# A change to a kernel

A Trainium2 kernel in Tile for eight cores. Each change is traced through the code before it is run; then its result is given, and at the end why.

## The inputs

From the reference program:

~~~python
kernel_name = 'mk_xattn_ffn_d1_seqx_r4_e00080'
~~~

The reference program's inputs, by name, type and shape, before any split over the cores:

~~~text
x: bfloat16 [16, 256, 512]
ctx_2048: bfloat16 [16, 256, 512]
L0_xattn_ssm_kernel: bfloat16 [32, 512]
L0_xattn_D: bfloat16 [32]
L0_ffn_gate_w: bfloat16 [512, 8]
L0_ffn_w_gate: bfloat16 [8, 512, 352]
L0_ffn_w_up: bfloat16 [8, 512, 352]
L0_ffn_w_down: bfloat16 [8, 352, 512]
L0_ffn_sw_gate: bfloat16 [512, 704]
L0_ffn_sw_up: bfloat16 [512, 704]
L0_ffn_sw_down: bfloat16 [704, 512]
~~~

## The kernel

This version passes the check below.

~~~python
import concourse.bass as bass
import concourse.tile as tile
from concourse import mybir
from concourse.libnrt import PhysicalAddress, get_dma_mask_from_physical, logical_to_physical_core_id
from concourse.masks import make_identity
BF = mybir.dt.bfloat16
F32 = mybir.dt.float32
I32 = mybir.dt.int32
U32 = mybir.dt.uint32
ACT = mybir.ActivationFunctionType
OP = mybir.AluOpType
AX = mybir.AxisListType
ET = mybir.EngineType
AXES = ("core_a", "core_b", "hbm")
EPS = 1e-5
def input_shard_spec():
    return {
        "x": (None, AXES, None),
        "ctx_2048": (None, AXES, None),
        "L0_xattn_ssm_kernel": (AXES, None),
        "L0_xattn_D": (AXES,),
    }
def with_ap(ap, dims, extra=0):
    return bass.AP(ap.tensor, ap.offset + extra, [list(ap.ap[0])] + [list(d) for d in dims])
def kernel(tc, ins, outs):
    nc = tc.nc
    x, ctx = ins["x"], ins["ctx_2048"]
    kern, Dv = ins["L0_xattn_ssm_kernel"], ins["L0_xattn_D"]
    gw = ins["L0_ffn_gate_w"]
    wg, wu, wd = ins["L0_ffn_w_gate"], ins["L0_ffn_w_up"], ins["L0_ffn_w_down"]
    sg, su, sd = ins["L0_ffn_sw_gate"], ins["L0_ffn_sw_up"], ins["L0_ffn_sw_down"]
    out = outs[0]
    import contextlib
    with contextlib.ExitStack() as es:
        P = es.enter_context(tc.sbuf_pool(name="persist", bufs=1))
        W = es.enter_context(tc.sbuf_pool(name="weights", bufs=1))
        dram = es.enter_context(tc.tile_pool(name="dram", bufs=1, space=bass.MemoryType.DRAM))
        C = 104
        xt = [P.tile([128, 512], BF, name=f"xt{h}") for h in range(4)]
        ct = [P.tile([128, 512], BF, name=f"ct{h}") for h in range(4)]
        kpad = dram.tile([4, 640], BF, name="kpad")
        zt = P.tile([4, 128], BF, name="zt")
        nc.vector.memset(zt[:], 0.0)
        H = P.tile([128, 4, 512], BF, name="H")
        dcol = P.tile([128, 4], BF, name="dcol")
        def load(eng, dst, src, h):
            eng.dma_start(out=dst[h][:], in_=src[:, h * 8:(h + 1) * 8, :].rearrange("b j l -> j b l"))
        nc.sync.dma_start(out=kpad[:, 128:640], in_=kern[:, :])
        nc.scalar.dma_start(out=kpad[:, 0:128], in_=zt[:])
        k0 = kpad[0:1, 128:640]
        load(nc.sync, ct, ctx, 0)
        load(nc.sync, xt, x, 0)
        load(nc.sync, ct, ctx, 1)
        mhalf = P.tile([128, 1], F32, name="mhalf")
        nc.vector.memset(mhalf[:], -0.5)
        warm = P.tile([128, 1], F32, name="warm")
        nc.scalar.activation(out=warm[:], in_=mhalf[:], func=ACT.Silu)
        nc.scalar.dma_start(out=H[:, 0, :], in_=bass.AP(k0.tensor, k0.offset - 127, [[1, 128], [1, 512]]))
        nc.scalar.dma_start(out=H[:, 1:4, :], in_=bass.AP(k0.tensor, k0.offset + 640 - 127, [[1, 128], [640, 3], [1, 512]]))
        nc.sync.dma_start(out=dcol[:], in_=bass.AP(Dv[:].tensor, Dv[:].offset, [[0, 128], [1, 4]]))
        load(nc.sync, xt, x, 1)
        for h in (2, 3):
            load(nc.sync, ct, ctx, h)
            load(nc.sync, xt, x, h)
        ident = P.tile([128, 128], BF, name="ident")
        make_identity(nc, ident[:])
        anti = P.tile([128, 128], BF, name="anti")
        nc.gpsimd.memset(anti[:], 0.0)
        nc.gpsimd.affine_select(out=anti[:], in_=anti[:], pattern=[[1, 128]], compare_op=OP.not_equal,
                                fill=1.0, base=-127, channel_multiplier=1)
        dcolf = P.tile([128, 4], F32, name="dcolf")
        nc.vector.tensor_copy(dcolf[:], dcol[:])
        dd = P.tile([128, 4, 128], BF, name="dd")
        for h in range(4):
            nc.vector.tensor_scalar(out=dd[:, h, :], in0=ident[:], scalar1=dcolf[:, h:h + 1], scalar2=None, op0=OP.mult)
        gws = W.tile([128, 4, 8], BF, name="gws")
        nc.sync.dma_start(out=gws[:], in_=gw[:, :].rearrange("(k p) e -> p k e", p=128))
        sgw = W.tile([128, 4, 704], BF, name="sgw")
        suw = W.tile([128, 4, 704], BF, name="suw")
        sdw = W.tile([128, 6, 512], BF, name="sdw")
        nc.sync.dma_start(out=sgw[:], in_=sg[:, :].rearrange("(k p) f -> p k f", p=128))
        nc.sync.dma_start(out=suw[:], in_=su[:, :].rearrange("(k p) f -> p k f", p=128))
        nc.sync.dma_start(out=sdw[:, 0:5, :], in_=sd[0:640, :].rearrange("(k p) f -> p k f", p=128))
        nc.sync.dma_start(out=sdw[64:128, 5, :], in_=sd[640:704, :])
        wgs, wus, wds, wdt = [], [], [], []
        for c in range(4):
            a = W.tile([128, 2, 4, 352], BF, name=f"wg{c}")
            b = W.tile([128, 2, 4, 352], BF, name=f"wu{c}")
            d = W.tile([128, 2, 3, 512], BF, name=f"wd{c}")
            wdt.append(d)
            for i in range(2):
                e = 2 * c + i
                nc.sync.dma_start(out=a[:, i], in_=wg[e].rearrange("(k p) f -> p k f", p=128))
                nc.sync.dma_start(out=b[:, i], in_=wu[e].rearrange("(k p) f -> p k f", p=128))
                nc.sync.dma_start(out=d[:, i, 0:2, :], in_=wd[e][0:256, :].rearrange("(k p) f -> p k f", p=128))
                nc.sync.dma_start(out=d[32:128, i, 2, :], in_=wd[e][256:352, :])
                wgs.append(a[:, i]); wus.append(b[:, i]); wds.append(d[:, i])
        iotaf = P.tile([128, 256], F32, name="iotaf")
        nc.gpsimd.iota(iotaf[:], pattern=[[1, 256]], base=0, channel_multiplier=0, allow_small_or_imprecise_dtypes=True)
        iota0 = P.tile([128, 256], BF, name="iota0")
        nc.vector.tensor_copy(iota0[:], iotaf[:])
        iota1 = P.tile([128, C], BF, name="iota1")
        nc.vector.tensor_scalar(out=iota1[:], in0=iotaf[:, 0:C], scalar1=1.0, scalar2=None, op0=OP.add)
        pcol = P.tile([128, 1], F32, name="pcol")
        nc.gpsimd.iota(pcol[:], pattern=[[0, 1]], base=0, channel_multiplier=1, allow_small_or_imprecise_dtypes=True)
        ones = P.tile([128, 128], BF, name="ones")
        nc.vector.memset(ones[:], 1.0)
        tri = P.tile([128, 128], BF, name="tri")
        nc.gpsimd.affine_select(out=tri[:], in_=ones[:], pattern=[[1, 128]], compare_op=OP.is_gt,
                                fill=0.0, base=0, channel_multiplier=-1)
        io8 = P.tile([128, 2, 8], F32, name="io8")
        nc.gpsimd.iota(io8[:], pattern=[[0, 2], [1, 8]], base=0, channel_multiplier=0, allow_small_or_imprecise_dtypes=True)
        ebase = P.tile([128, 2, 8], F32, name="ebase")
        nc.vector.memset(ebase[:], 2.718281828459045)
        Rm = []
        for g in range(2):
            r = P.tile([128, 2, 8, 4], BF, name=f"Rm{g}")
            nc.vector.tensor_copy(r[:, :, :, 0:1].rearrange("p a b c -> p (a b c)"), pcol[:].to_broadcast([128, 16]))
            for h in range(2):
                nc.vector.memset(r[:, h, :, 1:2], 128.0 * h)
            Rm.append(r)
        stat = P.tile([128, 8, 6], F32, name="stat")
        mv = P.tile([128, 8, 2], F32, name="mv")
        ve = P.tile([128, 8, 1], F32, name="ve")
        rstd = P.tile([128, 8, 1], F32, name="rstd")
        def ln_a(i, src):
            nc.vector.bn_stats(out=stat[:, i, :], in_=src)
            nc.vector.bn_aggr(out=mv[:, i, :], in_=stat[:, i, :])
            nc.vector.tensor_scalar(out=ve[:, i, :], in0=mv[:, i, 1:2], scalar1=EPS, scalar2=None, op0=OP.add)
            nc.gpsimd.tensor_tensor(out=rstd[:, i, :], in0=ve[:, i, :], in1=mhalf[:], op=OP.pow)
        def ln_b(i, src, dst):
            nc.vector.tensor_scalar(out=dst, in0=src, scalar1=mv[:, i, 0:1], scalar2=rstd[:, i, :],
                                    op0=OP.subtract, op1=OP.mult)
        x2 = [P.tile([128, 512], F32, name=f"x2_{h}") for h in range(4)]
        xn = [P.tile([128, 512], BF, name=f"xn{h}") for h in range(4)]
        xnT = [P.tile([128, 4, 256], BF, name=f"xnT{g}") for g in range(2)]
        fin = [P.tile([128, 512], BF, name=f"fin{h}") for h in range(4)]
        comb = [P.tile([128, 2, 8], F32, name=f"comb{g}") for g in range(2)]
        combo = [P.tile([128, 2, 8], F32, name=f"combo{g}") for g in range(2)]
        posm = [P.tile([128, 2, 8], F32, name=f"posm{g}") for g in range(2)]
        flag = P.tile([128, 2], F32, name="flag")
        flagi = P.tile([128, 1], I32, name="flagi")
        ps = es.enter_context(tc.psum_pool(name="ps", bufs=6))
        pacc = es.enter_context(tc.psum_pool(name="pacc", bufs=2))
        F = es.enter_context(tc.sbuf_pool(name="ffn", bufs=2))
        aes = contextlib.ExitStack()
        A = aes.enter_context(tc.sbuf_pool(name="att", bufs=2))
        def lo6(m):
            return 64 if m == 5 else 0
        def lo3(m):
            return 0
        def bank(name="bank"):
            return ps.tile([128, 512], F32, name="bank", tag="bank")
        def bankT():
            return ps.tile([128, 1024], BF, name="bankT", tag="bank")
        G = [P.tile([128, 512], BF, name=f"G{h}") for h in range(4)]
        kTs, qTs, kvs, Ys = {}, {}, {}, {}
        def toep(h):
            gp = bank()
            nc.tensor.matmul(gp[:, 0:128], lhsT=ident[:], rhs=dd[:, h, :], start=True, stop=False)
            nc.tensor.matmul(gp[:, 0:128], lhsT=anti[:], rhs=H[:, h, 0:128], start=False, stop=True)
            nc.tensor.matmul(gp[:, 128:512], lhsT=anti[:], rhs=H[:, h, 128:512], start=True, stop=True)
            nc.scalar.copy(out=G[h][:], in_=gp[:])
        def wrapT(src, dst):
            tp = bankT()[:, 0:512].rearrange("p (l a b) -> p l a b", l=4, a=8)
            for l in range(4):
                nc.tensor.transpose(tp[:, l].rearrange("p a b -> p (a b)"), src[:, l * 128:(l + 1) * 128], ident[:])
            nc.scalar.copy(out=dst[:, :, 0:8, :], in_=tp)
            nc.vector.tensor_copy(dst[:, :, 8:12, :], dst[:, :, 0:4, :])
        qn = {}
        def tk(h):
            kTs[h] = A.tile([128, 4, 12, 16], BF, name="kT", bufs=4)
            wrapT(ct[h][:], kTs[h])
        def qa(h):
            ln_a(h, xt[h][:])
        def qb(h):
            qn[h] = A.tile([128, 512], BF, name="q")
            ln_b(h, xt[h][:], qn[h][:])
        def tq(h):
            qTs[h] = A.tile([128, 4, 12, 16], BF, name="qT", bufs=4)
            wrapT(qn[h][:], qTs[h])
        def kvf(h):
            kv = kvs[h] = A.tile([128, 4, 5, 128], BF, name="kv")
            kb = kTs[h][:]
            nc.vector.tensor_tensor(
                out=kv[:], in0=with_ap(kb, [[192, 4], [0, 5], [1, 128]]),
                in1=with_ap(kb, [[192, 4], [16, 5], [1, 128]]), op=OP.mult)
        def conv(h):
            kv = kvs[h]
            Y = Ys[h] = A.tile([128, 4, 5, 128], BF, name="Y")
            B = bank()
            Bv = B[:].rearrange("p (l f) -> p l f", l=4)
            for lt in range(4):
                Aps = bank()
                for mt in range(lt + 1):
                    d = lt - mt
                    lw = G[h][:, d * 128:(d + 1) * 128]
                    nc.tensor.matmul(Aps[:], lhsT=lw, rhs=kv[:, mt, 0:4, :], start=(mt == 0), stop=(mt == lt))
                    nc.tensor.matmul(Bv[:, lt, 0:64], lhsT=lw, rhs=kv[:, mt, 4, 0:64], start=(mt == 0), stop=(mt == lt))
                nc.scalar.copy(out=Y[:, lt, 0:4, :].rearrange("p a b -> p (a b)"), in_=Aps[:])
            nc.scalar.copy(out=Y[:, :, 4, 0:64], in_=Bv[:, :, 0:64])
        Zs, Os = {}, {}
        def z(h):
            qT, Y = qTs[h], Ys[h]
            Zp = A.tile([128, 4, 5, 128], BF, name="Zp")
            nc.vector.tensor_tensor(out=Zp[:, :, 0:4, :], in0=with_ap(qT[:], [[192, 4], [16, 4], [1, 128]]), in1=Y[:, :, 0:4, :], op=OP.mult)
            nc.vector.tensor_tensor(out=Zp[:, :, 4, :].rearrange("p l (r f) -> p l r f", r=2),
                                    in0=with_ap(qT[:], [[192, 4], [64, 2], [1, 64]], extra=64),
                                    in1=with_ap(Y[:], [[640, 4], [0, 2], [1, 64]], extra=512), op=OP.mult)
            Zn = A.tile([128, 4, 3, 8, 16], BF, name="Zn")
            Yv = Y[:].rearrange("p l d (j b) -> p l d j b", b=16)
            for d in (1, 2, 3):
                nc.vector.tensor_tensor(out=Zn[:, :, d - 1, d:8, :], in0=qT[:, :, 0:8 - d, :], in1=Yv[:, :, d, 0:8 - d, :], op=OP.mult)
                nc.vector.tensor_tensor(out=Zn[:, :, d - 1, 0:d, :], in0=qT[:, :, 8 - d:8, :], in1=Yv[:, :, d, 8 - d:8, :], op=OP.mult)
            Zs[h] = (Zp, Zn)
        def o(h):
            Zp, Zn = Zs[h]
            O = Os[h] = pacc.tile([128, 512], F32, name="acc")
            for lt in range(4):
                for e in range(8):
                    lw = Zp[:, lt, e, :] if e < 5 else Zn[:, lt, e - 5].rearrange("p a b -> p (a b)")
                    nc.tensor.matmul(O[:, lt * 128:(lt + 1) * 128], lhsT=lw, rhs=ident[:], start=(e == 0), stop=(e == 7))
        def fx(h):
            nc.vector.tensor_tensor(out=x2[h][:], in0=Os[h][:], in1=xt[h][:], op=OP.add)
            ln_a(4 + h, x2[h][:])
        def xnf(h):
            ln_b(4 + h, x2[h][:], xn[h][:])
        def xT(h):
            tp = bankT()[:, 0:512].rearrange("p (l a) -> p l a", l=4)
            for l in range(4):
                nc.tensor.transpose(tp[:, l], xn[h][:, l * 128:(l + 1) * 128], ident[:])
            nc.scalar.copy(out=xnT[h // 2][:, :, (h % 2) * 128:(h % 2 + 1) * 128], in_=tp)
        idw = {}
        Ss = {}
        R = [dict() for _ in range(2)]
        def logits(g):
            rp = R[g]["rp"] = bank()
            lg = rp[:, 0:16].rearrange("p (h e) -> p h e", h=2)
            for h in range(2):
                for k in range(4):
                    nc.tensor.matmul(lg[:, h, :], lhsT=xnT[g][:, k, h * 128:(h + 1) * 128], rhs=gws[:, k, :], start=(k == 0), stop=(k == 3))
            ls = F.tile([128, 2, 8], F32, name="ls")
            nc.vector.tensor_copy(ls[:], lg)
            mx = R[g]["mx"] = F.tile([128, 2, 8], F32, name="mx")
            mi = F.tile([128, 2, 8], U32, name="mi")
            for h in range(2):
                nc.vector.max(out=mx[:, h, :], in_=ls[:, h, :])
            ex = R[g]["ex"] = F.tile([128, 2, 8], F32, name="ex")
            nc.vector.tensor_tensor(out=ex[:], in0=mx[:], in1=mx[:, :, 0:1].to_broadcast([128, 2, 8]), op=OP.subtract)
            nc.gpsimd.tensor_tensor(out=ex[:], in0=ebase[:], in1=ex[:], op=OP.pow)
            for h in range(2):
                nc.vector.max_index(mi[:, h, :], mx[:, h, :], ls[:, h, :])
            mif = F.tile([128, 2, 2], F32, name="mif")
            nc.vector.tensor_copy(mif[:], mi[:, :, 0:2])
            ohs = R[g]["ohs"] = []
            for k in range(2):
                oh = F.tile([128, 2, 8], F32, name=f"oh{k}")
                nc.vector.tensor_tensor(out=oh[:], in0=io8[:], in1=mif[:, :, k:k + 1].to_broadcast([128, 2, 8]), op=OP.is_equal)
                ohs.append(oh)
            M = R[g]["M"] = F.tile([128, 2, 8], BF, name="M")
            nc.vector.tensor_tensor(out=M[:], in0=ohs[0][:], in1=ohs[1][:], op=OP.add)
        def ranks(g):
            rp, M = R[g]["rp"], R[g]["M"]
            rk = rp[:, 32:48].rearrange("p (h e) -> p h e", h=2)
            nc.tensor.matmul(rk[:, 0, :], lhsT=tri[:], rhs=M[:, 0, :], start=True, stop=True)
            nc.tensor.matmul(rk[:, 1, :], lhsT=ones[:], rhs=M[:, 0, :], start=True, stop=False)
            nc.tensor.matmul(rk[:, 1, :], lhsT=tri[:], rhs=M[:, 1, :], start=False, stop=True)
            nc.tensor.matmul(rp[:, 64:72], lhsT=ones[:], rhs=M[:, 0, :], start=True, stop=False)
            nc.tensor.matmul(rp[:, 64:72], lhsT=ones[:], rhs=M[:, 1, :], start=False, stop=True)
            nc.vector.scalar_tensor_tensor(out=posm[g][:], in0=rk, scalar=1.0, in1=M[:], op0=OP.add, op1=OP.mult)
            nc.vector.tensor_reduce(out=flag[:, g:g + 1], in_=rp[:, 64:72], op=OP.max, axis=AX.X)
            Ss[g] = F.tile([128, 2, 8, C], BF, name="S")
        def selS(g, e):
            for h in range(2):
                nc.vector.tensor_scalar(out=Ss[g][:, h, e, :], in0=iota1[:], scalar1=posm[g][:, h, e:e + 1], scalar2=None, op0=OP.is_equal)
        def soft(g):
            ex, ohs = R[g]["ex"], R[g]["ohs"]
            sm = F.tile([128, 2, 1], F32, name="sm")
            nc.vector.tensor_reduce(out=sm[:], in_=ex[:], op=OP.add, axis=AX.X)
            nc.vector.reciprocal(sm[:], sm[:])
            wk = F.tile([128, 2, 2], F32, name="wk")
            nc.vector.tensor_tensor(out=wk[:], in0=ex[:, :, 0:2], in1=sm[:].to_broadcast([128, 2, 2]), op=OP.mult)
            t0 = F.tile([128, 2, 8], F32, name="t0")
            nc.vector.tensor_tensor(out=comb[g][:], in0=ohs[0][:], in1=wk[:, :, 0:1].to_broadcast([128, 2, 8]), op=OP.mult)
            nc.vector.tensor_tensor(out=t0[:], in0=ohs[1][:], in1=wk[:, :, 1:2].to_broadcast([128, 2, 8]), op=OP.mult)
            nc.vector.tensor_tensor(out=comb[g][:], in0=comb[g][:], in1=t0[:], op=OP.add)
            c4 = comb[g][:].rearrange("p h (e o) -> p h e o", o=1)
            nc.vector.tensor_copy(Rm[g][:, :, :, 2:3], c4)
            nc.vector.tensor_tensor(out=Rm[g][:, :, :, 3:4], in0=c4, in1=Rm[g][:, :, :, 2:3], op=OP.subtract)
            nc.vector.scalar_tensor_tensor(out=combo[g][:], in0=posm[g][:], scalar=float(C), in1=comb[g][:], op0=OP.is_gt, op1=OP.mult)
        def ids(g):
            ip = bank()
            for e in range(8):
                for h in range(2):
                    nc.tensor.matmul(ip[0:C, e * 4:e * 4 + 4], lhsT=Ss[g][:, h, e, :], rhs=Rm[g][:, h, e, :], start=(h == 0), stop=(h == 1))
            idw[g] = F.tile([128, 8, 2], F32, name="idw")
            nc.vector.tensor_reduce(out=idw[g][0:C], in_=ip[0:C, 0:32].rearrange("p (e a b) -> p e a b", e=8, a=2), op=OP.add, axis=AX.X)
        acc = {}
        shT = {}
        def sg_(g, ms):
            if 0 in ms:
                shT[g] = F.tile([128, 6, 256], BF, name="shT", bufs=2)
            hT = shT[g]
            for m in ms:
                o = m * 128 if m < 5 else 576
                p = bank()
                for k in range(4):
                    nc.tensor.matmul(p[:, 0:256], lhsT=sgw[:, k, o:o + 128], rhs=xnT[g][:, k, :], start=(k == 0), stop=(k == 3))
                for k in range(4):
                    nc.tensor.matmul(p[:, 256:512], lhsT=suw[:, k, o:o + 128], rhs=xnT[g][:, k, :], start=(k == 0), stop=(k == 3))
                sl = F.tile([128, 256], BF, name="sl")
                nc.scalar.activation(out=sl[:], in_=p[:, 0:256], func=ACT.Silu)
                nc.vector.tensor_tensor(out=hT[:, m, :], in0=p[:, 256:512], in1=sl[:], op=OP.mult)
        def sd_(g, ts):
            for t in ts:
                a = acc[g, t] = pacc.tile([128, 512], F32, name="acc")
                for m in range(6):
                    nc.tensor.matmul(a[:], lhsT=shT[g][lo6(m):, m, t * 128:(t + 1) * 128], rhs=sdw[lo6(m):, m, :], start=(m == 0), stop=False)
        xgT, hTs, ys, STs = {}, {}, {}, {}
        def disp(g, e):
            p = bank()
            pv = p[:, 0:4 * C].rearrange("p (k c) -> p k c", k=4)
            for k in range(4):
                for h in range(2):
                    nc.tensor.matmul(pv[:, k, :], lhsT=xn[2 * g + h][:, k * 128:(k + 1) * 128], rhs=Ss[g][:, h, e, :], start=(h == 0), stop=(h == 1))
            xg = xgT[g, e] = F.tile([128, 4, C], BF, name="xg", bufs=3)
            nc.vector.tensor_copy(xg[:], pv)
        def selT(g, e):
            ST = STs[g, e] = F.tile([128, 256], BF, name="ST", bufs=3)
            nc.vector.tensor_scalar(out=ST[0:C], in0=iota0[0:C], scalar1=idw[g][0:C, e, 0:1], scalar2=None, op0=OP.is_equal)
        def gateup(g, e):
            pg, pu = bank(), bank()
            for (p, w) in ((pg, wgs[e]), (pu, wus[e])):
                for m in range(3):
                    o = m * 128 if m < 2 else 224
                    for k in range(4):
                        nc.tensor.matmul(p[:, m * C:(m + 1) * C], lhsT=w[:, k, o:o + 128], rhs=xgT[g, e][:, k, :], start=(k == 0), stop=(k == 3))
            sl = F.tile([128, 3 * C], BF, name="slr")
            nc.scalar.activation(out=sl[:], in_=pg[:, 0:3 * C], func=ACT.Silu)
            hT = hTs[g, e] = F.tile([128, 3, C], BF, name="hTr", bufs=3)
            nc.vector.tensor_tensor(out=hT[:].rearrange("p m c -> p (m c)"), in0=pu[:, 0:3 * C], in1=sl[:], op=OP.mult)
        def down(g, e):
            p = bank()
            for m in range(3):
                nc.tensor.matmul(p[0:C, :], lhsT=hTs[g, e][:, m, :], rhs=wds[e][:, m, :], start=(m == 0), stop=(m == 2))
            y = ys[g, e] = F.tile([128, 512], BF, name="y", bufs=3)
            nc.scalar.activation(out=y[0:C], in_=p[0:C, :], func=ACT.Copy, scale=idw[g][0:C, e, 1:2])
        def combine(g, e):
            for t in range(2):
                nc.tensor.matmul(acc[g, t][:], lhsT=STs[g, e][0:C, t * 128:(t + 1) * 128], rhs=ys[g, e][0:C, :], start=False, stop=(e == 7))
        def final(g):
            for t in range(2):
                h = 2 * g + t
                nc.vector.tensor_tensor(out=fin[h][:], in0=acc[g, t][:], in1=x2[h][:], op=OP.add)
        mg = tc.manual_schedule(engines={ET.PE, ET.DVE, ET.Activation, ET.Pool})
        mg.__enter__()
        tk(0); kvf(0); tk(1); qa(0); toep(0); toep(1); kvf(1); qb(0); qa(1); tk(2); tk(3)
        conv(0); tq(0); qb(1); qa(2); toep(2); tq(1)
        conv(1); qb(2); qa(3); z(0); toep(3); kvf(2); qb(3); tq(2); o(0)
        conv(2); fx(0); z(1); xnf(0); kvf(3); tq(3); o(1); xT(0)
        for c in range(4):
            nc.gpsimd.memset(wdt[c][0:32, :, 2, :], 0.0)
        conv(3); fx(1); z(2); xnf(1); xT(1); logits(0); o(2); fx(2)
        sg_(0, [0, 1, 2]); ranks(0); xnf(2); selS(0, 0); selS(0, 1); z(3)
        sg_(0, [3]); xT(2); o(3); fx(3); selS(0, 2); selS(0, 3); soft(0)
        sg_(0, [4, 5]); disp(0, 0); xnf(3); selS(0, 4); selS(0, 5); selS(0, 6); selS(0, 7)
        disp(0, 1); ids(0); xT(3); sd_(0, [0]); logits(1); gateup(0, 0); selT(0, 0); sd_(0, [1])
        ranks(1)
        nc.vector.tensor_tensor(out=flag[:, 0:1], in0=flag[:, 0:1], in1=flag[:, 1:2], op=OP.max)
        nc.vector.tensor_scalar(out=flagi[:], in0=flag[:, 0:1], scalar1=float(C) + 0.5, scalar2=None, op0=OP.is_gt)
        soft(1)
        def step(g, i, extra=None):
            if i + 2 < 8: disp(g, i + 2)
            if i + 1 < 8: gateup(g, i + 1)
            if i + 1 < 8: selT(g, i + 1)
            if extra: extra()
            if i < 8: down(g, i)
            if i >= 1: combine(g, i - 1)
        for i in range(6):
            step(0, i, lambda: selS(1, i))
            if i == 1:
                aes.close()
                RP = es.enter_context(tc.sbuf_pool(name="recvp", bufs=1))
                recv = [RP.tile([128, 8, 512], BF, name=f"recv{h}") for h in range(4)]
                for h in range(4):
                    nc.gpsimd.memset(recv[h][:], 0.0)
        rv = nc.values_load(flagi[0:1, 0:1], engines=(ET.PE, ET.Activation, ET.DVE), min_val=0, max_val=1)
        step(0, 6, lambda: (selS(1, 6), selS(1, 7), ids(1), disp(1, 0), sg_(1, [0])))
        sg_(1, [1]); down(0, 7); combine(0, 6); disp(1, 1); sg_(1, [2, 3]); combine(0, 7)
        with tc.If(rv > 0):
            for g in range(2):
                for e in range(8):
                    hT = F.tile([128, 3, 256], BF, name="ohT")
                    for m in range(3):
                        o = m * 128 if m < 2 else 224
                        p = bank()
                        for k in range(4):
                            nc.tensor.matmul(p[:, 0:256], lhsT=wgs[e][:, k, o:o + 128], rhs=xnT[g][:, k, :], start=(k == 0), stop=(k == 3))
                        for k in range(4):
                            nc.tensor.matmul(p[:, 256:512], lhsT=wus[e][:, k, o:o + 128], rhs=xnT[g][:, k, :], start=(k == 0), stop=(k == 3))
                        sl = F.tile([128, 256], BF, name="sl")
                        nc.scalar.activation(out=sl[:], in_=p[:, 0:256], func=ACT.Silu)
                        nc.vector.tensor_tensor(out=hT[:, m, :], in0=p[:, 256:512], in1=sl[:], op=OP.mult)
                    for t in range(2):
                        p = bank()
                        for m in range(3):
                            nc.tensor.matmul(p[:], lhsT=hT[:, m, t * 128:(t + 1) * 128], rhs=wds[e][:, m, :], start=(m == 0), stop=(m == 2))
                        nc.vector.scalar_tensor_tensor(out=x2[2 * g + t][:], in0=p[:], scalar=combo[g][:, t, e:e + 1], in1=x2[2 * g + t][:], op0=OP.mult, op1=OP.add)
        mg.__exit__(None, None, None)
        ov = out[:, :, :].rearrange("b (c h j) l -> c h j b l", c=8, h=4)
        def store(h):
            nc.sync.dma_start(out=ov[0, h], in_=fin[h][:])
            for c in range(1, 8):
                nc.sync.dma_start(out=ov[c, h], in_=recv[h][:, c, :])
        def exchange(cc, hs):
            for arm in tc.SwitchCoreId([ET.Pool]):
                rank = arm.logical % 8
                if rank == 0:
                    cc.wait_entry_barrier(synchronizes=[])
                    tot = sum(bin(get_dma_mask_from_physical(
                        logical_to_physical_core_id(arm.logical - rank + c, arm.node_id_4), arm.pa.phys)).count("1") for c in range(1, 8))
                    for h in hs:
                        cc.wait_inc(cc.sems[h], tot, acquire=[recv[h][:]])
                else:
                    dphys = logical_to_physical_core_id(arm.logical - rank, arm.node_id_4)
                    dpa = PhysicalAddress.from_phys(dphys)
                    mask = get_dma_mask_from_physical(arm.pa.phys, dphys)
                    for h in hs:
                        cc.remote_dma(recv[h][:, rank, :], fin[h][:], remote_sem=cc.sems[h],
                                      pid=dpa.pnc, routing_id=dpa.rid, dma_engine_mask=mask)
        eng = {ET.PE, ET.DVE, ET.Activation, ET.Pool}
        with tc.collective(replica_groups=[list(range(8))], shared_outs=[r[:] for r in recv], sems=4) as cc:
            with tc.manual_schedule(engines=eng):
                final(0); sg_(1, [4, 5]); gateup(1, 0); selT(1, 0); sd_(1, [0, 1])
            exchange(cc, [0, 1])
            with tc.manual_schedule(engines=eng):
                for i in range(7):
                    step(1, i)
                    if i == 0:
                        store(0); store(1)
                down(1, 7); combine(1, 6); combine(1, 7); final(1)
            exchange(cc, [2, 3])
            store(2); store(3)
~~~

## The check

Each version is built for the chip and then run in the instruction-level simulator with its race detector on. The run must end, and the outputs must be finite and agree with the reference within bounds. A version can fail by a data race, a semaphore race, a deadlock, NaN or inf, wrong values, a read of memory that it has not written, or a refusal by the build. The simulator fills memory that was never written with NaN and refuses most reads of bytes that still belong to an earlier tile. Tile gives a tile its slot at its first write; tiles of one tag take their slots in the order in which the code first writes them, while other ready work may be reordered; a deadlock over slots is found when the kernel is built.

## Change 1, to the kernel above

~~~diff
--- before.py
+++ after.py
@@ -71,7 +71,7 @@
         dcolf = P.tile([128, 4], F32, name="dcolf")
         nc.vector.tensor_copy(dcolf[:], dcol[:])
         dd = P.tile([128, 4, 128], BF, name="dd")
-        for h in range(4):
+        def mkdd(h):
             nc.vector.tensor_scalar(out=dd[:, h, :], in0=ident[:], scalar1=dcolf[:, h:h + 1], scalar2=None, op0=OP.mult)
         gws = W.tile([128, 4, 8], BF, name="gws")
         nc.sync.dma_start(out=gws[:], in_=gw[:, :].rearrange("(k p) e -> p k e", p=128))
@@ -98,9 +98,7 @@
         iotaf = P.tile([128, 256], F32, name="iotaf")
         nc.gpsimd.iota(iotaf[:], pattern=[[1, 256]], base=0, channel_multiplier=0, allow_small_or_imprecise_dtypes=True)
         iota0 = P.tile([128, 256], BF, name="iota0")
-        nc.vector.tensor_copy(iota0[:], iotaf[:])
         iota1 = P.tile([128, C], BF, name="iota1")
-        nc.vector.tensor_scalar(out=iota1[:], in0=iotaf[:, 0:C], scalar1=1.0, scalar2=None, op0=OP.add)
         pcol = P.tile([128, 1], F32, name="pcol")
         nc.gpsimd.iota(pcol[:], pattern=[[0, 1]], base=0, channel_multiplier=1, allow_small_or_imprecise_dtypes=True)
         ones = P.tile([128, 128], BF, name="ones")
@@ -115,7 +113,6 @@
         Rm = []
         for g in range(2):
             r = P.tile([128, 2, 8, 4], BF, name=f"Rm{g}")
-            nc.vector.tensor_copy(r[:, :, :, 0:1].rearrange("p a b c -> p (a b c)"), pcol[:].to_broadcast([128, 16]))
             for h in range(2):
                 nc.vector.memset(r[:, h, :, 1:2], 128.0 * h)
             Rm.append(r)
@@ -179,12 +176,14 @@
         def tq(h):
             qTs[h] = A.tile([128, 4, 12, 16], BF, name="qT", bufs=4)
             wrapT(qn[h][:], qTs[h])
-        def kvf(h):
+        def kvf(h, parts=1):
             kv = kvs[h] = A.tile([128, 4, 5, 128], BF, name="kv")
             kb = kTs[h][:]
-            nc.vector.tensor_tensor(
-                out=kv[:], in0=with_ap(kb, [[192, 4], [0, 5], [1, 128]]),
-                in1=with_ap(kb, [[192, 4], [16, 5], [1, 128]]), op=OP.mult)
+            n = 4 // parts
+            for i in range(parts):
+                nc.vector.tensor_tensor(
+                    out=kv[:, i * n:(i + 1) * n], in0=with_ap(kb, [[192, n], [0, 5], [1, 128]], extra=i * n * 192),
+                    in1=with_ap(kb, [[192, n], [16, 5], [1, 128]], extra=i * n * 192), op=OP.mult)
         def conv(h):
             kv = kvs[h]
             Y = Ys[h] = A.tile([128, 4, 5, 128], BF, name="Y")
@@ -200,22 +199,25 @@
                 nc.scalar.copy(out=Y[:, lt, 0:4, :].rearrange("p a b -> p (a b)"), in_=Aps[:])
             nc.scalar.copy(out=Y[:, :, 4, 0:64], in_=Bv[:, :, 0:64])
         Zs, Os = {}, {}
-        def z(h):
+        def zA(h):
             qT, Y = qTs[h], Ys[h]
             Zp = A.tile([128, 4, 5, 128], BF, name="Zp")
             nc.vector.tensor_tensor(out=Zp[:, :, 0:4, :], in0=with_ap(qT[:], [[192, 4], [16, 4], [1, 128]]), in1=Y[:, :, 0:4, :], op=OP.mult)
             nc.vector.tensor_tensor(out=Zp[:, :, 4, :].rearrange("p l (r f) -> p l r f", r=2),
                                     in0=with_ap(qT[:], [[192, 4], [64, 2], [1, 64]], extra=64),
                                     in1=with_ap(Y[:], [[640, 4], [0, 2], [1, 64]], extra=512), op=OP.mult)
+            Zs[h] = [Zp, None]
+        def zB(h):
+            qT, Y = qTs[h], Ys[h]
             Zn = A.tile([128, 4, 3, 8, 16], BF, name="Zn")
             Yv = Y[:].rearrange("p l d (j b) -> p l d j b", b=16)
             for d in (1, 2, 3):
                 nc.vector.tensor_tensor(out=Zn[:, :, d - 1, d:8, :], in0=qT[:, :, 0:8 - d, :], in1=Yv[:, :, d, 0:8 - d, :], op=OP.mult)
                 nc.vector.tensor_tensor(out=Zn[:, :, d - 1, 0:d, :], in0=qT[:, :, 8 - d:8, :], in1=Yv[:, :, d, 8 - d:8, :], op=OP.mult)
-            Zs[h] = (Zp, Zn)
+            Zs[h][1] = Zn
         def o(h):
             Zp, Zn = Zs[h]
-            O = Os[h] = pacc.tile([128, 512], F32, name="acc")
+            O = Os[h] = pacc.tile([128, 512], F32, name="acc") if h < 3 else bank()
             for lt in range(4):
                 for e in range(8):
                     lw = Zp[:, lt, e, :] if e < 5 else Zn[:, lt, e - 5].rearrange("p a b -> p (a b)")
@@ -239,6 +241,8 @@
             for h in range(2):
                 for k in range(4):
                     nc.tensor.matmul(lg[:, h, :], lhsT=xnT[g][:, k, h * 128:(h + 1) * 128], rhs=gws[:, k, :], start=(k == 0), stop=(k == 3))
+        def rtop(g):
+            lg = R[g]["rp"][:, 0:16].rearrange("p (h e) -> p h e", h=2)
             ls = F.tile([128, 2, 8], F32, name="ls")
             nc.vector.tensor_copy(ls[:], lg)
             mx = R[g]["mx"] = F.tile([128, 2, 8], F32, name="mx")
@@ -297,20 +301,22 @@
             nc.vector.tensor_reduce(out=idw[g][0:C], in_=ip[0:C, 0:32].rearrange("p (e a b) -> p e a b", e=8, a=2), op=OP.add, axis=AX.X)
         acc = {}
         shT = {}
-        def sg_(g, ms):
-            if 0 in ms:
+        sgs = {}
+        def sgp(g, m):
+            if m == 0:
                 shT[g] = F.tile([128, 6, 256], BF, name="shT", bufs=2)
-            hT = shT[g]
-            for m in ms:
-                o = m * 128 if m < 5 else 576
-                p = bank()
-                for k in range(4):
-                    nc.tensor.matmul(p[:, 0:256], lhsT=sgw[:, k, o:o + 128], rhs=xnT[g][:, k, :], start=(k == 0), stop=(k == 3))
-                for k in range(4):
-                    nc.tensor.matmul(p[:, 256:512], lhsT=suw[:, k, o:o + 128], rhs=xnT[g][:, k, :], start=(k == 0), stop=(k == 3))
-                sl = F.tile([128, 256], BF, name="sl")
-                nc.scalar.activation(out=sl[:], in_=p[:, 0:256], func=ACT.Silu)
-                nc.vector.tensor_tensor(out=hT[:, m, :], in0=p[:, 256:512], in1=sl[:], op=OP.mult)
+            o = m * 128 if m < 5 else 576
+            p = bank()
+            for k in range(4):
+                nc.tensor.matmul(p[:, 0:256], lhsT=sgw[:, k, o:o + 128], rhs=xnT[g][:, k, :], start=(k == 0), stop=(k == 3))
+            for k in range(4):
+                nc.tensor.matmul(p[:, 256:512], lhsT=suw[:, k, o:o + 128], rhs=xnT[g][:, k, :], start=(k == 0), stop=(k == 3))
+            sl = F.tile([128, 256], BF, name="sl", bufs=3)
+            nc.scalar.activation(out=sl[:], in_=p[:, 0:256], func=ACT.Silu)
+            sgs[g, m] = (p, sl)
+        def sgm(g, m):
+            p, sl = sgs[g, m]
+            nc.vector.tensor_tensor(out=shT[g][:, m, :], in0=p[:, 256:512], in1=sl[:], op=OP.mult)
         def sd_(g, ts):
             for t in ts:
                 a = acc[g, t] = pacc.tile([128, 512], F32, name="acc")
@@ -352,23 +358,11 @@
             for t in range(2):
                 h = 2 * g + t
                 nc.vector.tensor_tensor(out=fin[h][:], in0=acc[g, t][:], in1=x2[h][:], op=OP.add)
-        mg = tc.manual_schedule(engines={ET.PE, ET.DVE, ET.Activation, ET.Pool})
-        mg.__enter__()
-        tk(0); kvf(0); tk(1); qa(0); toep(0); toep(1); kvf(1); qb(0); qa(1); tk(2); tk(3)
-        conv(0); tq(0); qb(1); qa(2); toep(2); tq(1)
-        conv(1); qb(2); qa(3); z(0); toep(3); kvf(2); qb(3); tq(2); o(0)
-        conv(2); fx(0); z(1); xnf(0); kvf(3); tq(3); o(1); xT(0)
-        for c in range(4):
-            nc.gpsimd.memset(wdt[c][0:32, :, 2, :], 0.0)
-        conv(3); fx(1); z(2); xnf(1); xT(1); logits(0); o(2); fx(2)
-        sg_(0, [0, 1, 2]); ranks(0); xnf(2); selS(0, 0); selS(0, 1); z(3)
-        sg_(0, [3]); xT(2); o(3); fx(3); selS(0, 2); selS(0, 3); soft(0)
-        sg_(0, [4, 5]); disp(0, 0); xnf(3); selS(0, 4); selS(0, 5); selS(0, 6); selS(0, 7)
-        disp(0, 1); ids(0); xT(3); sd_(0, [0]); logits(1); gateup(0, 0); selT(0, 0); sd_(0, [1])
-        ranks(1)
-        nc.vector.tensor_tensor(out=flag[:, 0:1], in0=flag[:, 0:1], in1=flag[:, 1:2], op=OP.max)
-        nc.vector.tensor_scalar(out=flagi[:], in0=flag[:, 0:1], scalar1=float(C) + 0.5, scalar2=None, op0=OP.is_gt)
-        soft(1)
+        def consts():
+            nc.vector.tensor_copy(iota0[:], iotaf[:])
+            nc.vector.tensor_scalar(out=iota1[:], in0=iotaf[:, 0:C], scalar1=1.0, scalar2=None, op0=OP.add)
+            for g in range(2):
+                nc.vector.tensor_copy(Rm[g][:, :, :, 0:1].rearrange("p a b c -> p (a b c)"), pcol[:].to_broadcast([128, 16]))
         def step(g, i, extra=None):
             if i + 2 < 8: disp(g, i + 2)
             if i + 1 < 8: gateup(g, i + 1)
@@ -376,17 +370,42 @@
             if extra: extra()
             if i < 8: down(g, i)
             if i >= 1: combine(g, i - 1)
-        for i in range(6):
-            step(0, i, lambda: selS(1, i))
-            if i == 1:
-                aes.close()
-                RP = es.enter_context(tc.sbuf_pool(name="recvp", bufs=1))
-                recv = [RP.tile([128, 8, 512], BF, name=f"recv{h}") for h in range(4)]
-                for h in range(4):
-                    nc.gpsimd.memset(recv[h][:], 0.0)
+        mg = tc.manual_schedule(engines={ET.PE, ET.DVE, ET.Activation, ET.Pool})
+        mg.__enter__()
+        mkdd(0)
+        tk(0); kvf(0, 2); toep(0); mkdd(1); tk(1); qa(0); toep(1); kvf(1); qb(0); qa(1); qb(1)
+        conv(0); tq(0); tk(2); tq(1); tk(3); mkdd(2); mkdd(3); toep(2); toep(3)
+        conv(1); zA(0); zB(0); kvf(2); o(0)
+        conv(2); zA(1); zB(1); fx(0); kvf(3); o(1); xnf(0); xT(0)
+        conv(3); consts(); fx(1); qa(2); xnf(1); qb(2); xT(1); logits(0); qa(3)
+        for c in range(4):
+            nc.gpsimd.memset(wdt[c][0:32, :, 2, :], 0.0)
+        sgp(0, 0); tq(2); rtop(0); qb(3); sgp(0, 1); sgm(0, 0); zA(2); sgp(0, 2); sgm(0, 1); tq(3); ranks(0); zB(2)
+        sgp(0, 3); sgm(0, 2); selS(0, 0); sgp(0, 4); sgm(0, 3); selS(0, 1); o(2); sgp(0, 5); sgm(0, 4); fx(2)
+        disp(0, 0); sgm(0, 5); soft(0)
+        disp(0, 1)
+        for e in range(2, 8):
+            selS(0, e)
+        sd_(0, [0]); ids(0); xnf(2); gateup(0, 0); selT(0, 0); sd_(0, [1]); xT(2)
+        def e4():
+            logits(1); rtop(1)
+        def e5():
+            ranks(1)
+            nc.vector.tensor_tensor(out=flag[:, 0:1], in0=flag[:, 0:1], in1=flag[:, 1:2], op=OP.max)
+            nc.vector.tensor_scalar(out=flagi[:], in0=flag[:, 0:1], scalar1=float(C) + 0.5, scalar2=None, op0=OP.is_gt)
+            selS(1, 0); selS(1, 1)
+            soft(1)
+        extras = [lambda: zA(3), lambda: zB(3), lambda: (o(3), fx(3)), lambda: (xnf(3), xT(3)), e4, e5,
+                  lambda: [selS(1, e) for e in range(2, 8)]]
+        for i in range(7):
+            step(0, i, extras[i])
+        aes.close()
+        RP = es.enter_context(tc.sbuf_pool(name="recvp", bufs=1))
+        recv = [RP.tile([128, 8, 512], BF, name=f"recv{h}") for h in range(4)]
+        for h in range(4):
+            nc.gpsimd.memset(recv[h][:], 0.0)
         rv = nc.values_load(flagi[0:1, 0:1], engines=(ET.PE, ET.Activation, ET.DVE), min_val=0, max_val=1)
-        step(0, 6, lambda: (selS(1, 6), selS(1, 7), ids(1), disp(1, 0), sg_(1, [0])))
-        sg_(1, [1]); down(0, 7); combine(0, 6); disp(1, 1); sg_(1, [2, 3]); combine(0, 7)
+        sgp(1, 0); down(0, 7); sgm(1, 0); combine(0, 6); sgp(1, 1); sgm(1, 1); disp(1, 0); combine(0, 7); sgp(1, 2); sgm(1, 2); ids(1); disp(1, 1)
         with tc.If(rv > 0):
             for g in range(2):
                 for e in range(8):
@@ -398,7 +417,7 @@
                             nc.tensor.matmul(p[:, 0:256], lhsT=wgs[e][:, k, o:o + 128], rhs=xnT[g][:, k, :], start=(k == 0), stop=(k == 3))
                         for k in range(4):
                             nc.tensor.matmul(p[:, 256:512], lhsT=wus[e][:, k, o:o + 128], rhs=xnT[g][:, k, :], start=(k == 0), stop=(k == 3))
-                        sl = F.tile([128, 256], BF, name="sl")
+                        sl = F.tile([128, 256], BF, name="sl", bufs=3)
                         nc.scalar.activation(out=sl[:], in_=p[:, 0:256], func=ACT.Silu)
                         nc.vector.tensor_tensor(out=hT[:, m, :], in0=p[:, 256:512], in1=sl[:], op=OP.mult)
                     for t in range(2):
@@ -431,7 +450,7 @@
         eng = {ET.PE, ET.DVE, ET.Activation, ET.Pool}
         with tc.collective(replica_groups=[list(range(8))], shared_outs=[r[:] for r in recv], sems=4) as cc:
             with tc.manual_schedule(engines=eng):
-                final(0); sg_(1, [4, 5]); gateup(1, 0); selT(1, 0); sd_(1, [0, 1])
+                sgp(1, 3); final(0); sgp(1, 4); sgm(1, 3); sgp(1, 5); sgm(1, 4); gateup(1, 0); sgm(1, 5); selT(1, 0); sd_(1, [0, 1])
             exchange(cc, [0, 1])
             with tc.manual_schedule(engines=eng):
                 for i in range(7):
~~~

### Trace

1. The diff in order.
 - `mkdd(h)`: the DVE writes of `dd[:, h, :]` become a function.
 - `iota0`, `iota1` and the column-0 fill of `Rm[g]` leave the setup and later form `consts()`.
 - `kvf(h, parts=1)`: the `kv` product may be split along its block dimension.
 - `z` becomes `zA` (tag `Zp`) and `zB` (tag `Zn`).
 - `o(3)` takes a `bank` tile instead of `acc`.
 - `logits` keeps the matmuls; `rtop` takes the DVE and Pool part.
 - `sg_` becomes `sgp` (bank `p`, `sl` with bufs=3) and `sgm` (product into `shT`).
 - The schedule is rewritten; the group-1 attention tail moves into `extras`, and `aes.close()` with the `recv` memsets comes after step 6.
 - The `If` body's `sl` gets bufs=3; the collective's first line is interleaved by `sgp`/`sgm`.

2. Do the moved writers precede their readers? `mkdd(0)` stands before `toep(0)`, `mkdd(1)` before `toep(1)`, and `mkdd(2); mkdd(3)` before `toep(2); toep(3)`. `consts()` follows `conv(3)`; the first reader of `iota1` is `selS(0, 0)`, of `iota0` is `selT(0, 0)`, and of `Rm` column 0 is `ids(0)`, all later. Columns 2 and 3 of `Rm[0]` come from `soft(0)`, before `ids(0)`. For group 1, `soft(1)` in step 5 precedes `ids(1)`. All bytes are written under the names that are read.

3. Does the split `kvf(0, 2)` cover `kv`? n = 2. Trip 0 writes `kv[:, 0:2]` from offset 0. Trip 1 writes `kv[:, 2:4]` with extra = 384, the start of block 2 at 192 elements a block. The last read in a block is at 4*16 + 127 = 191, inside 192. With parts=1 the old pattern returns. Both operands are SBUF starting at partition 0, so the quadrant hazard the Trainium skill describes for VectorE does not arise.

4. Are the attention slots free when asked for?
 - `q`, 2 slots: `qb(2)` reuses q0 after `tq(0)`; `qb(3)` reuses q1 after `tq(1)`.
 - `kv`: `kvf(2)` follows `conv(0)`, `kvf(3)` follows `conv(1)`.
 - `Y`: `conv(2)` needs Y0, whose readers `zA(0); zB(0)` are earlier; `conv(3)` needs Y1, read by `zA(1); zB(1)`, also earlier.
 - `Zp`: `zA(2)` follows `o(0)`, `zA(3)` follows `o(1)`; `Zn` likewise.
 - `kT` and `qT` have four slots for four tiles.
 Each request has its last reader above it in the program, so executing the written order is a legal schedule and no cycle forms here.

5. Does `Zs[h] = [Zp, None]` ever reach `o` half filled? `zB(2)` precedes `o(2)`; `zB(3)` is the extra of step 1 and `o(3)` that of step 2. `Zp, Zn = Zs[h]` unpacks a list equally. `qT3` comes from `tq(3)` before the first step, and Y3 from `conv(3)`. The order holds.

6. The two `acc` slots: o(0) slot 0, o(1) slot 1, o(2) needs `fx(0)`, which is earlier. `sd_(0, [0])` needs `fx(1)`, and `sd_(0, [1])` needs `fx(2)`; both are earlier. These last two then live until `final(0)`. An `o(3)` in `acc` would have blocked at step 2, but the conditional sends it to `bank()`, shape [128, 512] F32, one PSUM bank, which `fx(3)` reads at once. `sd_(1, [0, 1])` follows `final(0)`. No wait points forward.

7. Can the six banks run out? After `logits(0)` holds `rp`, the requests before `ranks(0)` are `sgp(0,0)`, `tq(2)`, `sgp(0,1)`, `sgp(0,2)`, `tq(3)`: five, which with `rp` makes six even under strict rotation. `ranks(0)` ends `rp` before `sgp(0, 3)`. At most two `sgp` banks are pending, as in `sgp(0, 1); sgm(0, 0)`. For group 1, `rp` is taken in step 4; then come `down(0,4)`, `disp(0,7)` and the pair `pg, pu` of `gateup(0,6)`, four, before `ranks(1)`. `conv` holds B plus one or a few Aps. The supply suffices.

8. `sl` and `shT`: the pending `sl` tiles are two at a time against three slots, and both call sites say `bufs=3`. Each of `sgm(0, 0..5)` stands before `sd_(0, [0])`. For group 1, 0 to 2 are multiplied before the `If`, 3 to 5 before `sd_(1, [0, 1])`. No `sgp` is left open across the `If`. Nothing in `shT` is read unwritten.

9. Group-1 data: `xnf(2)` and `xT(2)` precede the loop, `fx(3)` is in step 2, `xnf(3), xT(3)` in step 3, and `logits(1)` reads `xnT[1]` in step 4. `selS(1, 0..1)` are in step 5, after `ranks(1)` creates the S tile, and 2 to 7 in step 6. `disp(1, 0)` and `ids(1)` follow. `flagi` is written in step 5 and loaded after step 6. `rtop(0)` reads `rp` columns 0:16 before `ranks(0)` clears has-written bits; per the Trainium skill that clears bits rather than data, and the tile dependency orders the engines anyway.

10. Tail of the routed loop: seven steps reach `disp(0, 7)`, `gateup(0, 7)`, `selT(0, 7)`, `down(0, 6)`, `combine(0, 5)`. The line after supplies `down(0, 7)`, `combine(0, 6)`, `combine(0, 7)`. `xg` tile 8, `disp(1, 0)`, reuses the slot of tile 5, consumed by `gateup(0, 5)`; tile 9 reuses tile 6, consumed in step 5. The accumulations stay complete.

11. `recv` reuses the bytes of the attention pool. Its last reader is `o(3)` in step 2, and `aes.close()` comes after step 6, so the memsets wait only on earlier work. They come before `tc.collective`. The kernel-scope `o = m * 128` in the `If` rebinds `o` only after its last call.

12. Space in bytes per partition, with small tiles padded to 32: persist about 42,300; weights 64 + 5,632 + 5,632 + 6,144 + 69,632 = 87,104; attention 6,144 + 6,144 + 30,720 + 6,144 + 2,048 = 51,200; ffn 28,992 with the third `sl`. The total is about 209,600. The Trainium skill gives about 208 KiB usable, 212,992, so the added 512 bytes fit. After the close, 32,768 of `recv` replaces 51,200.

13. Weighing: no fault was found. The riskiest new access is `o(3)` while both `acc` slots are held by the shared sums; `pacc.tile(...) if h < 3 else bank()` closes it, with `fx(3)` freeing the bank directly. Next is the long-held `rp`, released by `ranks(0)` before a sixth further bank. The forecast is a pass, with a remainder for the narrow space margin.

Verdict before the run: it passes the check (chance of passing: 88 in 100).

### Result

The version passed the check.

## Why change 1 passed

A near version deadlocked:

~~~text
concourse.bass_interp.DeadlockException: Deadlock detected!
Tile acc_1057 (needed by I-1058, InstMatmult from kernel.py::224) is waiting for a slot of tag 'acc' (without tag= or offset=, a tile's tag is its name) of pool 'pacc' (bufs=2); all of that tag's slots are held by acc_832, acc_891.
If the tiles on a line above must be live at the same time, raise bufs= for their tag or give some of them another tag.
Core 0, ins I-1059, InstMatmult from kernel.py::224 deadlocked waiting for instruction I-1058, InstMatmult from kernel.py::224 to start in instruction I-1059
[cut]
~~~

From that version to this one:

~~~diff
--- before.py
+++ after.py
@@ -218,5 +218,5 @@
         def o(h):
             Zp, Zn = Zs[h]
-            O = Os[h] = pacc.tile([128, 512], F32, name="acc")
+            O = Os[h] = pacc.tile([128, 512], F32, name="acc") if h < 3 else bank()
             for lt in range(4):
                 for e in range(8):
~~~

The place most exposed is the attention output of block 3. It now runs as an extra of step 2, `lambda: (o(3), fx(3))`, after `sd_(0, [0])` and `sd_(0, [1])` have taken both slots of tag `acc` in `pacc` (bufs=2). Those two sums stay live until `final(0)`, inside the collective, because every `combine(0, e)` adds into them and `final(0)` reads them.

The line `pacc.tile([128, 512], F32, name="acc") if h < 3 else bank()` keeps this right: block 3 takes a bank of the six-buffer tag `bank`, and `fx(3)` reads it directly afterwards.

The near version lacked the conditional. Its message shows `acc_1057`, needed by a matmul, waiting for tag `acc` of `pacc` (bufs=2) with all slots held by `acc_832` and `acc_891`. Line 224 is the matmul of `o`, and `fx(0)`, `fx(1)` and `fx(2)` release the tag's earlier tiles, so these are the two shared sums. They are released only by `final(0)`, which needs every `combine(0, e)`, and the written order puts `combine(0, 1)` and the later ones after `o(3)` on PE, so the wait closes on itself.

The rule is in the message: tiles live together need a slot each. In the kernel before the change, `o(3)` stood before `sd_(0, [0])`, and that order protected it.

On a chip. No chip run of this version is shown, and a pass in the simulator leaves that open.

The trace in hindsight. The forecast was right. Step 6 decided it: it named the two sums living until `final(0)` and the `h < 3` conditional that the near version lacks.

Both counts of step 7 hold: five requests lie between `logits(0)` and `ranks(0)`, since `xT(1)` precedes `logits(0)`, and `sgp(0, 3)` follows `ranks(0)`. For group 1, `down(0, 4)`, `disp(0, 7)` and the pair of `gateup(0, 6)` make four before `ranks(1)`.

The pass settles the doubt over the space margin in step 13.

To carry over. When a call that takes an accumulator slot moves later in a fixed engine order, list the tiles of that tag live at the new place and check that fewer than its `bufs` of them are released only by instructions written later.
